# The per-group loads of the stacked query operand, from the DRAM scratch into q_st: which engine's queue issues them, and their place in the static schedule

A Trainium2 kernel in raw Bass, reviewed for correctness before it was run.

## The reference

~~~python
import numpy as np
import jax
import jax.numpy as jnp
def _softmax(x, axis=-1):
    return jax.nn.softmax(x, axis=axis)
def _gelu(x):
    return jax.nn.gelu(x, approximate=True)
def _silu(x):
    return jax.nn.silu(x)
def _sigmoid(x):
    return jax.nn.sigmoid(x)
def _layernorm(x, axis=-1, eps=1e-05):
    m = jnp.mean(x, axis=axis, keepdims=True)
    v = jnp.var(x, axis=axis, keepdims=True)
    return (x - m) / jnp.sqrt(v + eps)
def _scatter_add(tgt, idx, src, axis=0):
    return tgt.at[idx].add(src)
def _segment_sum(src, seg, n):
    return jax.ops.segment_sum(src, seg, n)
kernel_name = 'mk_decoder_postln_d1_seqx_r4_a68001'
def setup_inputs(seed: int=0):
    np.random.seed(seed)
    _w = jnp.asarray
    def _rec_inputs():
        import jax
        import jax.numpy as jnp
        _rk = jax.random.key(seed)
        x = -0.0002928 + 1 * jax.random.normal(jax.random.fold_in(_rk, 1), (16, 256, 256), jnp.float32)
        _lenS = 256 - jax.random.randint(jax.random.fold_in(_rk, 7), (16,), 0, max(1, 256 // 4) + 1, jnp.int32)
        _lenS2 = 256 - jax.random.randint(jax.random.fold_in(_rk, 8), (16,), 0, max(1, 256 // 4) + 1, jnp.int32)
        _ctx_1024P = jax.random.normal(jax.random.fold_in(_rk, 11), (16, 16, 256), jnp.float32)
        _ctx_1024c = jax.random.dirichlet(jax.random.fold_in(_rk, 511), 0.3 * jnp.ones((16,), jnp.float32), (16, 256))
        _ctx_1024t = jnp.einsum('bsk,bkd->bsd', _ctx_1024c, _ctx_1024P)
        _ctx_1024t = _ctx_1024t * jax.lax.rsqrt(jnp.mean(jnp.square(_ctx_1024t)) + 1e-12) * 0.953939
        ctx_1024 = -1.39393e-06 + 0.999914 * (_ctx_1024t + 0.3 * jax.random.normal(jax.random.fold_in(_rk, 611), (16, 256, 256), jnp.float32))
        _validS = jnp.arange(256)[None, :] < _lenS[:, None]
        _validS2 = jnp.arange(256)[None, :] < _lenS2[:, None]
        _causal = jnp.tril(jnp.ones((256, 256), dtype=bool))
        mask_BxS2_if1 = jnp.where(jnp.ones((16, 256), dtype=bool), 1, 0).astype(jnp.int32)
        return (x, ctx_1024, mask_BxS2_if1)
    x, ctx_1024, mask_BxS2_if1 = _rec_inputs()
    def _L0_attn_setup():
        import jax, jax.numpy as jnp
        import numpy as np
        D = 256
        D_FFN = 512
        CHUNK = 64
        def rms_norm(x, g, eps=1e-06):
            norm = jax.lax.rsqrt(jnp.mean(x * x, axis=-1, keepdims=True) + eps)
            return x * norm * g
        def bit_linear(x, w):
            x_scale = jnp.clip(jnp.max(jnp.abs(x), axis=-1, keepdims=True), 1e-05, None)
            x_q = jnp.clip(jnp.round(x / x_scale * 127.0), -128, 127)
            w_mean = jnp.mean(w)
            w_c = w - w_mean
            w_scale = jnp.clip(jnp.mean(jnp.abs(w_c)), 1e-05, None)
            w_q = jnp.clip(jnp.round(w_c / w_scale), -1, 1)
            y = jnp.einsum('bsi,oi->bso', x_q, w_q) * (w_scale * x_scale / 127.0)
            return y
        def chunked_scan(decay, value, chunk_size=CHUNK):
            b, s, d = decay.shape
            pad = (chunk_size - s % chunk_size) % chunk_size
            if pad > 0:
                decay = jnp.pad(decay, ((0, 0), (0, pad), (0, 0)), constant_values=1.0)
                value = jnp.pad(value, ((0, 0), (0, pad), (0, 0)), constant_values=0.0)
            n = (s + pad) // chunk_size
            dc = decay.reshape(b, n, chunk_size, d)
            vc = value.reshape(b, n, chunk_size, d)
            log_dc = jnp.log(jnp.clip(dc, 1e-10, None))
            cum_decay = jnp.exp(jnp.cumsum(log_dc, axis=2))
            weighted = vc / jnp.clip(cum_decay, 1e-10, None)
            intra = cum_decay * jnp.cumsum(weighted, axis=2)
            cd_t = jnp.moveaxis(cum_decay, 1, 0)
            in_t = jnp.moveaxis(intra, 1, 0)
            def step(state, inputs):
                cd_c, intra_c = inputs
                chunk_states = intra_c + cd_c * state[:, None, :]
                return (chunk_states[:, -1], chunk_states)
            init = jnp.zeros((b, d), dtype=decay.dtype)
            _, states = jax.lax.scan(step, init, (cd_t, in_t))
            states = jnp.moveaxis(states, 0, 1).reshape(b, n * chunk_size, d)
            return states[:, :s]
        def make_decay_bias(d):
            q = d // 4
            return jnp.concatenate([jnp.full((q,), -2.2, jnp.float32), jnp.zeros((2 * q,), jnp.float32), jnp.full((d - 3 * q,), 4.6, jnp.float32)])
        key = jax.random.key(seed)
        ks = jax.random.split(key, 7)
        b, s = (4, 1024)
        return {'x': jax.random.normal(ks[0], (b, s, D), jnp.float32), 'w_gate': jax.random.normal(ks[1], (D_FFN, D), jnp.float32) * 0.02, 'w_down': jax.random.normal(ks[2], (D, D_FFN), jnp.float32) * 0.02, 'w_a': jax.random.normal(ks[3], (D, D), jnp.float32) * 0.02, 'w_i': jax.random.normal(ks[4], (D, D), jnp.float32) * 0.02, 'w_v': jax.random.normal(ks[5], (D, D), jnp.float32) * 0.02, 'decay_bias': make_decay_bias(D), 'g_pre': jnp.ones((D,), jnp.float32), 'g_post': jnp.ones((D,), jnp.float32)}
    _L0_attn_all = _L0_attn_setup()
    _L0_attn_in = {k: v for k, v in _L0_attn_all.items() if k in ('w_gate', 'w_down', 'w_a', 'w_i', 'w_v', 'decay_bias', 'g_pre', 'g_post')}
    del _L0_attn_all
    def _L0_xattn_setup():
        import jax, jax.numpy as jnp
        import numpy as np
        B, S, E, H = (2, 512, 256, 16)
        D = E // H
        SCALE = 1.0 / np.sqrt(D)
        def rope_tables(seq_len, dim, dtype=jnp.float32):
            inv_freq = 1.0 / 10000.0 ** (jnp.arange(0, dim, 2, dtype=dtype) / dim)
            t = jnp.arange(seq_len, dtype=dtype)
            freqs = t[:, None] * inv_freq[None, :]
            emb = jnp.concatenate([freqs, freqs], axis=-1)
            return (jnp.cos(emb)[None, None], jnp.sin(emb)[None, None])
        def apply_rope(x, cos, sin):
            x2 = jnp.stack([-x[..., 1::2], x[..., 0::2]], axis=-1).reshape(x.shape)
            return x * cos + x2 * sin
        key = jax.random.key(seed)
        ks = jax.random.split(key, 12)
        std = 1.0 / np.sqrt(E)
        inp = {'query': jax.random.normal(ks[0], (B, S, E), jnp.float32), 'key': jax.random.normal(ks[1], (B, S, E), jnp.float32), 'value': jax.random.normal(ks[2], (B, S, E), jnp.float32), 'mask': jnp.ones((B, S), jnp.int32), 'Wq': jax.random.normal(ks[3], (E, E), jnp.float32) * std, 'bq': jax.random.normal(ks[4], (E,), jnp.float32) * std, 'Wk': jax.random.normal(ks[5], (E, E), jnp.float32) * std, 'bk': jax.random.normal(ks[6], (E,), jnp.float32) * std, 'Wv': jax.random.normal(ks[7], (E, E), jnp.float32) * std, 'bv': jax.random.normal(ks[8], (E,), jnp.float32) * std, 'Wo': jax.random.normal(ks[9], (E, E), jnp.float32) * std, 'bo': jax.random.normal(ks[10], (E,), jnp.float32) * std}
        return inp
    _L0_xattn_all = _L0_xattn_setup()
    _L0_xattn_in = {k: v for k, v in _L0_xattn_all.items() if k in ('Wq', 'bq', 'Wk', 'bk', 'Wv', 'bv', 'Wo', 'bo')}
    del _L0_xattn_all
    def _L0_ffn_setup():
        import jax, jax.numpy as jnp
        import numpy as np
        import math
        D_IN = 256
        FEATURES = (1024, 1024, 256)
        BATCH, SEQ = (8, 512)
        def _conn_dense(kernel_bool, x):
            w = jnp.where(kernel_bool, jnp.float32(1.0), jnp.float32(-1.0))
            return x @ w
        key = jax.random.key(seed)
        kx, kk0, kk1, kk2 = jax.random.split(key, 4)
        x = jax.random.normal(kx, (BATCH, SEQ, D_IN), dtype=jnp.float32)
        k0 = jax.random.randint(kk0, (2 * D_IN, FEATURES[0]), 0, 2).astype(jnp.bool_)
        k1 = jax.random.randint(kk1, (FEATURES[0], FEATURES[1]), 0, 2).astype(jnp.bool_)
        k2 = jax.random.randint(kk2, (FEATURES[1], FEATURES[2]), 0, 2).astype(jnp.bool_)
        s0 = jnp.asarray(1.0 / math.sqrt(2 * D_IN), dtype=jnp.float32)
        s1 = jnp.asarray(1.0 / math.sqrt(FEATURES[0]), dtype=jnp.float32)
        s2 = jnp.asarray(1.0 / math.sqrt(FEATURES[1]), dtype=jnp.float32)
        return {'x': x, 'k0': k0, 'k1': k1, 'k2': k2, 's0': s0, 's1': s1, 's2': s2}
    _L0_ffn_all = _L0_ffn_setup()
    _L0_ffn_in = {k: v for k, v in _L0_ffn_all.items() if k in ('k0', 'k1', 'k2', 's0', 's1', 's2')}
    del _L0_ffn_all
    return {'x': x, 'ctx_1024': ctx_1024, 'mask_BxS2_if1': mask_BxS2_if1, 'L0_attn_w_gate': _L0_attn_in['w_gate'], 'L0_attn_w_down': _L0_attn_in['w_down'], 'L0_attn_w_a': _L0_attn_in['w_a'], 'L0_attn_w_i': _L0_attn_in['w_i'], 'L0_attn_w_v': _L0_attn_in['w_v'], 'L0_attn_decay_bias': _L0_attn_in['decay_bias'], 'L0_attn_g_pre': _L0_attn_in['g_pre'], 'L0_attn_g_post': _L0_attn_in['g_post'], 'L0_xattn_Wq': _L0_xattn_in['Wq'], 'L0_xattn_bq': _L0_xattn_in['bq'], 'L0_xattn_Wk': _L0_xattn_in['Wk'], 'L0_xattn_bk': _L0_xattn_in['bk'], 'L0_xattn_Wv': _L0_xattn_in['Wv'], 'L0_xattn_bv': _L0_xattn_in['bv'], 'L0_xattn_Wo': _L0_xattn_in['Wo'], 'L0_xattn_bo': _L0_xattn_in['bo'], 'L0_ffn_k0': _L0_ffn_in['k0'], 'L0_ffn_k1': _L0_ffn_in['k1'], 'L0_ffn_k2': _L0_ffn_in['k2'], 'L0_ffn_s0': _L0_ffn_in['s0'], 'L0_ffn_s1': _L0_ffn_in['s1'], 'L0_ffn_s2': _L0_ffn_in['s2']}
def reference(x, ctx_1024, mask_BxS2_if1, L0_attn_w_gate, L0_attn_w_down, L0_attn_w_a, L0_attn_w_i, L0_attn_w_v, L0_attn_decay_bias, L0_attn_g_pre, L0_attn_g_post, L0_xattn_Wq, L0_xattn_bq, L0_xattn_Wk, L0_xattn_bk, L0_xattn_Wv, L0_xattn_bv, L0_xattn_Wo, L0_xattn_bo, L0_ffn_k0, L0_ffn_k1, L0_ffn_k2, L0_ffn_s0, L0_ffn_s1, L0_ffn_s2):
    import jax
    import jax.numpy as jnp
    def _L0_attn_ref(x, w_gate, w_down, w_a, w_i, w_v, decay_bias, g_pre, g_post):
        import jax, jax.numpy as jnp
        import numpy as np
        D = 256
        D_FFN = 512
        CHUNK = 64
        def rms_norm(x, g, eps=1e-06):
            norm = jax.lax.rsqrt(jnp.mean(x * x, axis=-1, keepdims=True) + eps)
            return x * norm * g
        def bit_linear(x, w):
            x_scale = jnp.clip(jnp.max(jnp.abs(x), axis=-1, keepdims=True), 1e-05, None)
            x_q = jnp.clip(jnp.round(x / x_scale * 127.0), -128, 127)
            w_mean = jnp.mean(w)
            w_c = w - w_mean
            w_scale = jnp.clip(jnp.mean(jnp.abs(w_c)), 1e-05, None)
            w_q = jnp.clip(jnp.round(w_c / w_scale), -1, 1)
            y = jnp.einsum('bsi,oi->bso', x_q, w_q) * (w_scale * x_scale / 127.0)
            return y
        def chunked_scan(decay, value, chunk_size=CHUNK):
            b, s, d = decay.shape
            pad = (chunk_size - s % chunk_size) % chunk_size
            if pad > 0:
                decay = jnp.pad(decay, ((0, 0), (0, pad), (0, 0)), constant_values=1.0)
                value = jnp.pad(value, ((0, 0), (0, pad), (0, 0)), constant_values=0.0)
            n = (s + pad) // chunk_size
            dc = decay.reshape(b, n, chunk_size, d)
            vc = value.reshape(b, n, chunk_size, d)
            log_dc = jnp.log(jnp.clip(dc, 1e-10, None))
            cum_decay = jnp.exp(jnp.cumsum(log_dc, axis=2))
            weighted = vc / jnp.clip(cum_decay, 1e-10, None)
            intra = cum_decay * jnp.cumsum(weighted, axis=2)
            cd_t = jnp.moveaxis(cum_decay, 1, 0)
            in_t = jnp.moveaxis(intra, 1, 0)
            def step(state, inputs):
                cd_c, intra_c = inputs
                chunk_states = intra_c + cd_c * state[:, None, :]
                return (chunk_states[:, -1], chunk_states)
            init = jnp.zeros((b, d), dtype=decay.dtype)
            _, states = jax.lax.scan(step, init, (cd_t, in_t))
            states = jnp.moveaxis(states, 0, 1).reshape(b, n * chunk_size, d)
            return states[:, :s]
        def make_decay_bias(d):
            q = d // 4
            return jnp.concatenate([jnp.full((q,), -2.2, jnp.float32), jnp.zeros((2 * q,), jnp.float32), jnp.full((d - 3 * q,), 4.6, jnp.float32)])
        h = rms_norm(x, g_pre)
        a = jax.nn.sigmoid(bit_linear(h, w_a) + decay_bias)
        i_gate = jax.nn.sigmoid(bit_linear(h, w_i))
        v = bit_linear(h, w_v)
        input_signal = jnp.sqrt(jnp.clip(1.0 - a * a, 1e-08, None)) * (i_gate * v)
        rec_out = chunked_scan(a, input_signal)
        ffn_out = bit_linear(jax.nn.silu(bit_linear(rms_norm(rec_out, g_post), w_gate)), w_down)
        return x + rec_out + ffn_out
    def _L0_xattn_ref(query, key, value, mask, Wq, bq, Wk, bk, Wv, bv, Wo, bo):
        import jax, jax.numpy as jnp
        import numpy as np
        B, S, E, H = (2, 512, 256, 16)
        D = E // H
        SCALE = 1.0 / np.sqrt(D)
        def rope_tables(seq_len, dim, dtype=jnp.float32):
            inv_freq = 1.0 / 10000.0 ** (jnp.arange(0, dim, 2, dtype=dtype) / dim)
            t = jnp.arange(seq_len, dtype=dtype)
            freqs = t[:, None] * inv_freq[None, :]
            emb = jnp.concatenate([freqs, freqs], axis=-1)
            return (jnp.cos(emb)[None, None], jnp.sin(emb)[None, None])
        def apply_rope(x, cos, sin):
            x2 = jnp.stack([-x[..., 1::2], x[..., 0::2]], axis=-1).reshape(x.shape)
            return x * cos + x2 * sin
        b, sq, _ = query.shape
        sk = key.shape[1]
        Q = (query @ Wq.T + bq).reshape(b, sq, H, D).transpose(0, 2, 1, 3)
        K = (key @ Wk.T + bk).reshape(b, sk, H, D).transpose(0, 2, 1, 3)
        V = (value @ Wv.T + bv).reshape(b, sk, H, D).transpose(0, 2, 1, 3)
        cos_q, sin_q = rope_tables(sq, D)
        cos_k, sin_k = rope_tables(sk, D)
        Q = apply_rope(Q, cos_q, sin_q)
        K = apply_rope(K, cos_k, sin_k)
        scores = jnp.einsum('bhqd,bhkd->bhqk', Q, K) * SCALE
        neg_inf = jnp.finfo(scores.dtype).min
        scores = jnp.where(mask[:, None, None, :] == 0, neg_inf, scores)
        attn = jax.nn.softmax(scores, axis=-1)
        out = jnp.einsum('bhqk,bhkd->bhqd', attn, V)
        out = out.transpose(0, 2, 1, 3).reshape(b, sq, E)
        return out @ Wo.T + bo
    def _L0_ffn_ref(x, k0, k1, k2, s0, s1, s2):
        import jax, jax.numpy as jnp
        import numpy as np
        import math
        D_IN = 256
        FEATURES = (1024, 1024, 256)
        BATCH, SEQ = (8, 512)
        def _conn_dense(kernel_bool, x):
            w = jnp.where(kernel_bool, jnp.float32(1.0), jnp.float32(-1.0))
            return x @ w
        h = jnp.concatenate([x, -x], axis=-1)
        h = s0 * _conn_dense(k0, h)
        h = jax.nn.relu(h) * 2
        h = s1 * _conn_dense(k1, h)
        h = jax.nn.relu(h) * 2
        h = s2 * _conn_dense(k2, h)
        return h
    x = _layernorm(x + _L0_attn_ref(x, L0_attn_w_gate, L0_attn_w_down, L0_attn_w_a, L0_attn_w_i, L0_attn_w_v, L0_attn_decay_bias, L0_attn_g_pre, L0_attn_g_post), axis=-1)
    x = _layernorm(x + _L0_xattn_ref(x, ctx_1024, ctx_1024, mask_BxS2_if1, L0_xattn_Wq, L0_xattn_bq, L0_xattn_Wk, L0_xattn_bk, L0_xattn_Wv, L0_xattn_bv, L0_xattn_Wo, L0_xattn_bo), axis=-1)
    x = _layernorm(x + _L0_ffn_ref(x, L0_ffn_k0, L0_ffn_k1, L0_ffn_k2, L0_ffn_s0, L0_ffn_s1, L0_ffn_s2), axis=-1)
    return x
_drawn_inputs = setup_inputs
def setup_inputs(seed=0):
    import zlib
    import numpy as np
    out = dict(_drawn_inputs(seed))
    spreads = {'L0_attn_g_pre': (1.0, 0.6), 'L0_attn_g_post': (1.0, 0.6)}
    factors = {'L0_attn_w_gate': 3.915,
     'L0_attn_w_down': 3.876,
     'L0_attn_w_a': 8.0,
     'L0_attn_w_i': 8.0,
     'L0_xattn_bq': 5.01,
     'L0_xattn_bk': 8.0}
    for name, (base, spread) in spreads.items():
        noise = np.random.default_rng([zlib.crc32(name.encode()), seed]).standard_normal(out[name].shape)
        drawn = base * np.exp(spread * noise) if base else spread * noise
        out[name] = jnp.asarray(drawn.astype(out[name].dtype))
    for name, factor in factors.items():
        out[name] = (out[name] * factor).astype(out[name].dtype)
    return out
~~~

## The kernel before

This version passed the check below.

Parts that the change does not touch are left out, as marked.

~~~python
from contextlib import ExitStack
import numpy as np
import concourse.bass as bass
from concourse import mybir
F32 = mybir.dt.float32
BF16 = mybir.dt.bfloat16
F16 = mybir.dt.float16
U8 = mybir.dt.uint8
I32 = mybir.dt.int32
ALU = mybir.AluOpType
ACT = mybir.ActivationFunctionType
AX = mybir.AxisListType
RADD = bass.bass_isa.ReduceOp.add
P = 128
NB, S, D = 16, 256, 256
H, DH = 16, 16
F_GATE = 512
F_FFN = 1024
CHUNK = 64
T = S
G = NB
NT = T // P
CT = D // P
HG = 4
NHG = H // HG
VW = 32
KT = F_FFN // P
KG = F_GATE // P
PARTS_Q = (0, 0, 1, 0, 2, 1)
PARTS_K = (0, 1, 0, 2, 0, 1)
R_MASK = len(PARTS_Q) * DH
R_MAX = R_MASK + 1
K_SCORE = R_MASK + 1
K_SHIFTED = R_MASK + 3
ROUND = 12582912.0
NEG = -3.3895313892515355e38
U_SCALE = 1e10
W1_SCALE = 1.0 / 16.0
CAP = 127.0 / 1e-5
TIMES = """
    w:gate V16.64 G47.05 | w:bias V83.5 | w:net V74.02 | loadx S60.34 | loadc S84.19 | scale A0 G9.76 V7.21
    stat1 G19.4 | round V10.37 | xqT P17.56 A17.72 | iv0 P27.85 A27.51 V28.47 | iv1 P27.78 A27.63 V28.7
    a P21.9 A20.75 | aT P26.56 A26.56 | sq A31.9 | ivT P31.41 V30.62 | cum V32.28 | recur V35.51
    rec P37.2 A43.51 V41.99 | max2 V43.41 | stat2 G47.97 | round2 V43.46 | rqT P47.98 A46.79
    gate0 P50.58 A47.73 V52.19 | gate1 P50.59 A53.16 V57.69 | stat3 G71.24 | round3 V58.45 | sqT0 P57.41 A55.1
    sqT1 P57.84 A56.17 | down P59.04 V64.12 | bn V64.44 G77.17 | x1 V66.09 | kv0 P32.27 A33.63 | kv1 P35.07 A44.41
    rotk G70.26 | krT P59.36 A61.3 V64.63 G86.77 | kput S46.94 | kget S74.29 | x1T P66.16 A66.57 | xb G110.54
    q P67.39 V66.93 | rotq G92.33 V67.01 | qrT P75.56 A72.73 V73.48 | qput S48.29 | qget S88.06
    score0 P89.3 V89.29 | score1 P90.76 V93.87 | score2 P95.49 V96.03 | score3 P99.31 V97.39 | score4 P100.88 V98.29
    score5 P103.28 V99.98 | score6 P104.73 V100.76 | score7 P105.41 V102.6 | max P106.34 A106.92 V110.99
    maxrow S92.77 | exp0.0 P111.72 A112.18 | exp0.1 P112.03 A113.38 | pv0 P115.58 | exp1.0 P114.28 A115.33
    exp1.1 P114.65 A117.11 | pv1 P116.95 A120.33 | exp2.0 P116.81 A118.25 | exp2.1 P120.22 A121.03 | pv2 P122.49
    exp3.0 P120.82 A121.53 | exp3.1 P121.44 A123.89 | pv3 P123.03 A124.28 | oTok P128.36 V126.43 | oT P133.3 A130.22
    wo P134.36 V130.45 | bn2 V131.67 G152.49 | x2 V136.5 | x2T P139.22 A140.63 V138.47
    l0_0 P140.45 A143.44 V140.55 | l0_1 P141.89 A149.55 V142.26 | l0_2 P143.46 A150.56 V145.8
    l0_3 P143.74 A150.74 V147.39 | l1_0.0 P149.67 | l1_0.1 P150.16 | l1_0.2 P150.48 | l1_0.3 P150.7 A151.34 V152.76
    l1_1.0 P153.81 | l1_1.1 P154.63 | l1_1.2 P155.78 | l1_1.3 P158.75 A157.36 V160.26 | l1_2.0 P159.39
    l1_2.1 P159.72 | l1_2.2 P162.1 | l1_2.3 P162.77 A161.98 V167.59 | l1_3.0 P163.6 | l1_3.1 P164.5 | l1_3.2 P166.43
    l1_3.3 P168.11 A171 V178.44 | l2.0 P186.87 | l2.1 P190.03 | l2.2 P192.09 | l2.3 P192.23 V190.41
    bn3 V225.06 G236.08 | out A233.07 | store S205.55
"""
BEGIN = [53.73 * g for g in range(G)]
ENGINES = ("PE", "ACT", "DVE", "POOL", "SP")
def times():
    table = {}
    for entry in TIMES.replace("\n", "|").split("|"):
        if entry.strip():
            step, *at = entry.split()
            table[step] = {ENGINES["PAVGS".index(t[0])]: float(t[1:]) for t in at}
    return table
AT = times()
def order(engine):
    steps = [(BEGIN[g] + at[engine], n, step, g)
             for n, (step, at) in enumerate(AT.items()) if engine in at
             for g in range(1 if step.startswith("w:") else G)]
    return [(step, g) for _, _, step, g in sorted(steps)]
A_ITEMS = {"xqT": ("ACT", "xqT"), "iv0": ("DVE", "iv0"), "iv1": ("DVE", "iv1"), "a": ("ACT", "a"),
           "aT": ("ACT", "aT"), "ivT": ("DVE", "ivT"), "rec": ("DVE", "rec"), "rqT": ("ACT", "rqT"),
           "gate0": ("ACT", "gate0"), "gate1": ("ACT", "gate1"), "sqT0": ("ACT", "sqT0"), "sqT1": ("ACT", "sqT1"),
           "down": ("DVE", "down"), "kv0": ("ACT", "kv0"), "kv1": ("ACT", "kv1"), "x1T": ("ACT", "x1T"),
           "q": ("DVE", "q"), "krT": ("DVE", "krT"), "qrT": ("DVE", "qrT"),
           "pv0": ("ACT", "pv1"), "pv2": ("ACT", "pv3")}
B_ITEMS = {**{f"score{u}": ("DVE", f"score{u}") for u in range(NT * NHG)}, "max": ("DVE", "max"),
           **{f"exp{i}.{c}": ("ACT", f"exp{i}.{c}") for i in range(NHG) for c in range(NT)},
           "oTok": ("DVE", "oTok"), "oT": ("ACT", "oT"), "wo": ("DVE", "wo"), "x2T": ("DVE", "x2T")}
C_ITEMS = {**{f"l0_{m}": ("DVE", f"l0_{m}") for m in range(KT // 2)},
           **{f"l1_{m}.0": ("DVE", f"l1_{m}.3") for m in range(KT // 2)}, "l2.0": ("DVE", "l2.3")}
class Ring:
    def __init__(self, items, full, free):
        self.full, self.free, self.where = full, free, {}
        until, n = [0.0] * len(full), [0] * len(full)
        for start, name, g in sorted((BEGIN[g] + AT[name]["PE"], name, g) for name in items for g in range(G)):
            engine, last = items[name]
            s = until.index(min(until))
            self.where[(name, g)] = (s, n[s])
            until[s] = BEGIN[g] + AT[last][engine]
            n[s] += 1
    def slot(self, g, name):
# ... lines 99 to 117 left out
class Own:
    def __init__(self, engine, sem):
        self.engine, self.sem, self.n = engine, sem, 0
    def mark(self, ins):
        self.n += 1
        ins.then_inc(self.sem, 1)
    def settle(self, ins=None):
        if ins is not None:
            self.mark(ins)
        self.engine.wait_ge(self.sem, self.n)
def build(nc, A, out):
    with ExitStack() as ctx:
        def sb(name, shape, dt):
            return ctx.enter_context(nc.sbuf_tensor(name, shape, dt))
        def sem(name):
            return ctx.enter_context(nc.semaphore(name))
# ... lines 134 to 137 left out
        bankA = [ctx.enter_context(nc.psum_tensor(f"bankA{i}", [P, 512], F32)) for i in range(2)]
        slotB = [ctx.enter_context(nc.psum_tensor(f"slotB{i}", [P, 1024], F32)) for i in range(2)]
        bankC = [ctx.enter_context(nc.psum_tensor(f"bankC{i}", [P, 512], F32)) for i in range(2)]
# ... lines 141 to 151 left out
        g_pre, g_post, bk, bq, bv, bo = (rows[:, i, :] for i in range(6))
        rope = sb("rope", [P, 2, NT, DH], F32)
        rbk = sb("rbk", [P, NT, D], F32)
        bo2 = sb("bo2", [P, D], F32)
# ... lines 156 to 166 left out
        xg = sb("xg", [P, NT, D], F32)
        xqT = sb("xqT", [P, CT, T], BF16)
        rqT = sb("rqT", [P, CT, T], BF16)
        iv = sb("iv", [P, NT, D], F32)
# ... lines 171 to 194 left out
        qpart = sb("qpart", [P, 3, CT, T], BF16)
        q_all = sb("q_st", [P, 2, H, T], BF16)
        k_all = sb("k_st", [P, 2, H, T], BF16)
        q_st = [q_all[:, i] for i in range(2)]
        k_st = [k_all[:, i] for i in range(2)]
        nmax = sb("nmax", [P, P], F32)
        m_hi = sb("m_hi", [NT * H, P], BF16)
# ... lines 202 to 232 left out
        scr = nc.dram_tensor("scr", [2, 2, 3, D, T], BF16).ap()
        mscr = nc.dram_tensor("mscr", [NB * S], BF16).ap()
        iva_in, gd_in, rows_in, kvw_in, ffn_in = (sem(n) for n in ("iva_in", "gd_in", "rows_in", "kvw_in", "ffn_in"))
        N_IVA, N_GD, N_ROWS, N_KVW, N_FFN = 3 * 16, 2 * 16, 3 * 16, 3 * 16, 5 * 16
        sum_asked, sum_done = sem("sum_asked"), sem("sum_done")
        consts, iva_s, gd_s, ffn_s, st_s, rbk_s = (sem(n) for n in ("consts", "iva_s", "gd_s", "ffn_s", "st_s", "rbk_s"))
        bvT_p, bvT_s, bo_p, bo_s, mask_out = (sem(n) for n in ("bvT_p", "bvT_s", "bo_p", "bo_s", "mask_out"))
        own_d, own_p, own_a = sem("own_d"), sem("own_p"), sem("own_a")
        ringA = Ring(A_ITEMS, [sem("a_full0"), sem("a_full1")], [sem("a_free0"), sem("a_free1")])
        ringB = Ring(B_ITEMS, [sem("b_full0"), sem("b_full1")], [sem("b_free0"), sem("b_free1")])
        ringC = Ring(C_ITEMS, [sem("c_full0"), sem("c_full1")], [sem("c_free0"), sem("c_free1")])
        x_in, c_in = count("x_in", 16), count("c_in", 16)
        xg_s, ssq1, mx1, np1, sc1, q1 = (count(n) for n in ("xg_s", "ssq1", "mx1", "np1", "sc1", "q1"))
        ig_s, sq_s, rec_s = count("ig_s", NT), count("sq_s"), count("rec_s")
        ssq2, mx2, np2, sc2, q2 = (count(n) for n in ("ssq2", "mx2", "np2", "sc2", "q2"))
        mx3, sc3, q3 = count("mx3"), count("sc3"), count("q3")
        mv_s, rstd_s, x1_s, xb_s = (count(n) for n in ("mv_s", "rstd_s", "x1_s", "xb_s"))
        kt_s, kh_s, kp1_s, kparts = (count(n) for n in ("kt_s", "kh_s", "kp1_s", "kparts"))
        qs_s, qr_s, qh_s, qparts = (count(n) for n in ("qs_s", "qr_s", "qh_s", "qparts"))
        kout, qout = count("kout", 16), count("qout", 16)
        kst_in, qst_in = count("kst_in", (len(PARTS_K) + 1) * 16), count("qst_in", len(PARTS_Q) * 16)
        mhi_s, max_in, pv_s = count("mhi_s"), count("max_in", 2 * NT * 16), count("pv_s", 2)
        mv2_s, rstd2_s, x2_s, xh_s = (count(n) for n in ("mv2_s", "rstd2_s", "x2_s", "xh_s"))
        h0h_s, h1h_s = count("h0h_s", KT // 2), count("h1h_s", KT // 2)
        mv3_s, rstd3_s, yn_s, out_s = count("mv3_s"), count("rstd3_s"), count("yn_s"), count("out_s", 16)
        x_v = A["x"].rearrange("(n p) d -> p n d", p=P)
        cT_v = A["ctxT"].rearrange("(c p) t -> p c t", p=P)
        out_v = out.rearrange("(n p) d -> p n d", p=P)
        def over_tokens(row):
            return row.unsqueeze(1).broadcast_to([P, NT, D])
        def heads(t):
            return t[:, :, :].rearrange("p n (h d) -> p n h d", d=DH)
        def flat(t):
            return t[:, :, :].rearrange("p a b -> p (a b)")
        cos_all = rope[:, 0, :, :].unsqueeze(2).broadcast_to([P, NT, H, DH])
        sin_all = [rope[:, 1, :, e::2].unsqueeze(2).broadcast_to([P, NT, H, DH // 2]) for e in range(2)]
        block = ctx.enter_context(nc.Block())
        @block.sync
        def _(sp):
            for i, name in enumerate(("waT", "wiT", "wvT")):
                sp.dma_start(w5s[i].rearrange("p (k n) -> p k n", n=D),
                             A[name].rearrange("(k p) n -> p k n", p=P)).then_inc(iva_in, 16)
            def loadx(g):
                if g >= 2:
                    sp.wait_ge(*x1_s.at(g - 2))
                sp.dma_start(x[g % 2][:, :, :], x_v[:, g * NT:(g + 1) * NT, :]).then_inc(x_in.sem, 16)
            def loadc(g):
                if g >= 2:
                    sp.wait_ge(*ringA.filled(g - 2, "kv1"))
                sp.dma_start(cT[g % 2][:, :, :], cT_v[:, :, g * T:(g + 1) * T]).then_inc(c_in.sem, 16)
            loadx(0)
            sp.dma_start(rows[:, :, :], A["rows"]).then_inc(rows_in, 16)
            sp.dma_start(rope[:, :, :, :], A["rope"]).then_inc(rows_in, 16)
            sp.dma_start(dbias[:, :], A["dbias"]).then_inc(rows_in, 16)
            sp.dma_start(w5s[3].rearrange("p (k n) -> p k n", n=F_GATE),
                         A["wgT"].rearrange("(k p) n -> p k n", p=P)).then_inc(gd_in, 16)
            sp.dma_start(w5s[4].rearrange("p (k n) -> p k n", n=D),
                         A["wdT"].rearrange("(k p) n -> p k n", p=P)).then_inc(gd_in, 16)
            sp.dma_start(w_kv[:, :, :], A["wkvT"].rearrange("(k p) n -> p k n", p=P)).then_inc(kvw_in, 16)
            loadc(0)
            sp.dma_start(w_q[:, :, :], A["wqT"].rearrange("(k p) n -> p k n", p=P)).then_inc(kvw_in, 16)
            sp.dma_start(w_o[:, :, :], A["woT"].rearrange("(k p) n -> p k n", p=P)).then_inc(kvw_in, 16)
            sp.dma_start(mask_s, A["mask"]).then_inc(ffn_in, 16)
            sp.dma_start(svec[:, :], A["svec"]).then_inc(ffn_in, 16)
            for k_8, name in ((k0_8, "k0"), (k1_8, "k1"), (k2_8, "k2")):
                sp.dma_start(k_8, A[name].rearrange("(k p) n -> p k n", p=P)).then_inc(ffn_in, 16)
            loadx(1)
            loadc(1)
            sp.wait_ge(ffn_s, 1)
            sp.dma_start(mscr.rearrange("(b s) -> b s", s=S), mneg).then_inc(mask_out, 16)
            def put(g, n, parts, made, gone):
                if g >= 2:
                    sp.wait_ge(*(kst_in, qst_in)[n].at(g - 2))
                sp.wait_ge(*made.at(g))
                sp.dma_start(scr[g % 2, n].rearrange("i (c p) t -> p (i c) t", p=P),
                             parts[:, :, :, :].rearrange("p i c t -> p (i c) t")).then_inc(gone.sem, 16)
            def kput(g):
                put(g, 0, kpart, kparts, kout)
            def qput(g):
                put(g, 1, qpart, qparts, qout)
            def stack(g, dst, n, which, arrived):
                for s, i in enumerate(which):
                    sp.dma_start(dst[DH * s:DH * (s + 1), :, :],
                                 scr[g % 2, n, i].rearrange("(h d) t -> d h t", d=DH)).then_inc(arrived.sem, 16)
            def kget(g):
                if g >= 2:
                    sp.wait_ge(*ringB.filled(g - 2, "exp3.1"))
                if g == 0:
                    sp.wait_ge(mask_out, 16)
                    sp.wait_ge(st_s, 1)
                sp.wait_ge(*kout.at(g))
                sp.dma_start(k_st[g % 2][R_MASK:R_MASK + 1, :, :],
                             mscr[g * T:(g + 1) * T].rearrange("(o t) -> o t", o=1)
                             .unsqueeze(1).broadcast_to([1, H, T])).then_inc(kst_in.sem, 16)
                stack(g, k_st[g % 2], 0, PARTS_K, kst_in)
            def qget(g):
                if g >= 2:
                    sp.wait_ge(*ringB.filled(g - 2, "exp3.1"))
                if g == 0:
                    sp.wait_ge(st_s, 1)
                sp.wait_ge(*qout.at(g))
                stack(g, q_st[g % 2], 1, PARTS_Q, qst_in)
            def maxrow(g):
                sp.wait_ge(*ringB.emptied(g, "max"))
                for r, m in ((R_MAX, m_hi), (R_MAX + 1, m_lo)):
                    for n in range(NT):
                        sp.dma_start(q_st[g % 2][r:r + 1, :, n * P:(n + 1) * P], m[n * H:(n + 1) * H, :])\
                          .then_inc(max_in.sem, 16)
            def store(g):
                sp.wait_ge(*yn_s.at(g))
                sp.dma_start(out_v[:, g * NT:(g + 1) * NT, :], x2[g % 2][:, :, :]).then_inc(out_s.sem, 16)
            def later(load):
                return lambda g: load(g + 2) if g + 2 < G else None
            steps = {"loadx": later(loadx), "loadc": later(loadc), "kput": kput, "kget": kget,
                     "qput": qput, "qget": qget, "maxrow": maxrow, "store": store}
            for step, g in order("SP"):
                steps[step](g)
            sp.wait_ge(*out_s.at(G - 1))
        @block.gpsimd
        def _(pool):
            own = Own(pool, own_p)
            pool.memset(ident[:, :], 0.0).then_inc(consts, 1)
            pool.memset(cst[:, 0:1], -ROUND)
            pool.memset(cst[:, 1:2], 1.0)
            pool.memset(half[:, :], -0.5)
            pool.wait_ge(consts, 1)
            pool.affine_select(out=ident[:, :], in_=ident[:, :], compare_op=ALU.not_equal, fill=1.0,
                               base=0, pattern=[[-1, P]], channel_multiplier=1).then_inc(consts, 1)
            pool.memset(nmax[:, :], 0.0)
            pool.memset(restart[:, :, :], 0.0)
            for i in range(2):
                ins = pool.memset(v_aug[i][:, :, :, :], 1.0)
            ins.then_inc(consts, 1)
            pool.wait_ge(rows_in, N_ROWS)
            bkh = over_tokens(bk).rearrange("p n (h d) -> p n h d", d=DH)
            rbh, t2h = heads(rbk), heads(kt2)
            pool.tensor_tensor(rbh, bkh, cos_all, ALU.mult)
            for e in range(2):
                ins = pool.tensor_tensor(t2h[:, :, :, e::2], bkh[:, :, :, 1 - e::2], sin_all[e], ALU.mult)
            own.settle(ins)
            pool.tensor_tensor(rbk[:, :, :], rbk[:, :, :], kt2[:, :, :], ALU.add).then_inc(rbk_s, 1)
            def all_sums(k, part):
                for i in range(2):
                    pool.wait_ge(sum_asked, 2 * k + i + 1)
                    pool.partition_all_reduce(wstat[:, 1 + 3 * i, part], wstat[:, 3 * i, part], P, RADD)\
                        .then_inc(sum_done, 1)
            def scale(g):
                pool.wait_ge(*x_in.at(g))
                if g >= 1:
# ... lines 382 to 436 left out
            def kparts_(g):
# ... lines 438 to 440 left out
                pool.tensor_tensor(kpart[:, 2], krest[:, :, :], kpart[:, 1], ALU.subtract).then_inc(kparts.sem, 1)
            def rotq(g):
                pool.wait_ge(*ringA.emptied(g, "q"))
                if g >= 1:
# ... lines 445 to 460 left out
            all_sums(0, slice(0, 3))
            steps = {"w:gate": lambda g: all_sums(1, slice(3, 5)), "scale": scale, "stat1": stat1, "stat2": stat2,
                     "stat3": stat3, "bn": norm1, "xb": xb, "rotk": rotk, "krT": kparts_, "rotq": rotq,
                     "bn2": norm2, "bn3": norm3}
            for step, g in order("POOL"):
                steps[step](g)
        @block.scalar
        def _(act):
# ... lines 469 to 472 left out
            act.wait_ge(rows_in, N_ROWS)
            def squares1(g):
                act.wait_ge(*x_in.at(g))
                for n in range(NT):
                    ins = act.activation(junk[:, 0, n, :], x[g % 2][:, n, :], ACT.Square, accum_out=st[g % 2][:, 0, n:n + 1])
                ins.then_inc(ssq1.sem, 1)
            def unround(g, name, dst):
                act.wait_ge(*ringA.filled(g, name))
                act.activation(dst, bankA[ringA.slot(g, name)][:, :], ACT.Identity, bias=neg_round)\
                   .then_inc(ringA.free_sem(g, name), 1)
            def input_gate(g, n):
# ... lines 484 to 488 left out
                act.activation(iv[:, n, :], bankA[ringA.slot(g, f"iv{n}")][:, 0:D], ACT.Sigmoid,
                               scale=st[g % 2][:, 6, n:n + 1]).then_inc(ig_s.sem, 1)
            def decay_raw(g):
                act.wait_ge(*sc1.at(g))
                act.wait_ge(*ringA.filled(g, "a"))
                for n in range(NT):
                    ins = act.activation(ya[:, n, :], bankA[ringA.slot(g, "a")][:, n * D:(n + 1) * D], ACT.Copy,
                                         scale=st[g % 2][:, 5, n:n + 1])
                ins.then_inc(ringA.free_sem(g, "a"), 1)
            def decay(g):
# ... lines 499 to 503 left out
            def complement(g):
                act.wait_ge(*ringA.emptied(g, "aT"))
                own.settle(act.activation(sq[:, :, :], av[:, :, :], ACT.Square))
                act.activation(sq[:, :, :], sq[:, :, :], ACT.Sqrt, scale=-1.0, bias=one1).then_inc(sq_s.sem, 1)
            def squares2(g):
                act.wait_ge(*ringA.filled(g, "rec"))
# ... lines 510 to 513 left out
            def gate(g, n):
# ... lines 515 to 517 left out
                act.activation(sg[:, n, :], bankA[ringA.slot(g, f"gate{n}")][:, :], ACT.Silu,
                               scale=st[g % 2][:, 15, n:n + 1]).then_inc(ringA.free_sem(g, f"gate{n}"), 1)
            def sqT_(g, k):
                if k == 0 and g >= 1:
                    act.wait_ge(*ringA.filled(g - 1, "down"))
                unround(g, f"sqT{k}", flat(sqT[:, 2 * k:2 * k + 2, :]))
            def kv(g, n):
                if n == 0 and g >= 1:
# ... lines 526 to 530 left out
                act.activation(kb[:, n, :], bank[:, 0:D], ACT.Copy)
                act.activation(v_aug[g % 2][:, n, :, 0:DH], bank[:, D:2 * D].rearrange("p (h d) -> p h d", d=DH),
                               ACT.Copy).then_inc(ringA.free_sem(g, f"kv{n}"), 1)
            def first_part(g, name, part, gone, done):
# ... lines 535 to 539 left out
            def x1T_(g):
                if g >= 1:
                    act.wait_ge(*ringA.filled(g - 1, "q"))
                act.wait_ge(*ringA.filled(g, "x1T"))
                act.activation(flat(x1T), bankA[ringA.slot(g, "x1T")][:, :], ACT.Copy)\
                   .then_inc(ringA.free_sem(g, "x1T"), 1)
            def max_high(g):
# ... lines 547 to 550 left out
            def exponentials(g, i, c):
# ... lines 552 to 557 left out
                act.activation(pr[i % 2][:, c, :, :].rearrange("p h s -> p (h s)"), slotB[ringB.slot(g, name)][:, :],
                               ACT.Exp, scale=DH ** -0.5).then_inc(ringB.free_sem(g, name), 1)
            def weighted(g, i):
                if i == 0 and g >= 1:
                    act.wait_ge(*ringB.filled(g - 1, "oTok"))
                act.wait_ge(*ringA.filled(g, f"pv{i}"))
                act.activation(oS[:, i:i + 2, :].rearrange("p h t -> p (h t)"), bankA[ringA.slot(g, f"pv{i}")][:, :],
                               ACT.Copy).then_inc(ringA.free_sem(g, f"pv{i}"), 1)
            def oT_(g):
                act.wait_ge(*ringB.filled(g, "oT"))
                act.activation(flat(oT), slotB[ringB.slot(g, "oT")][:, 0:512], ACT.Copy)\
                   .then_inc(ringB.free_sem(g, "oT"), 1)
            def x2_high(g):
                if g >= 1:
                    act.wait_ge(*ringC.filled(g - 1, f"l0_{KT // 2 - 1}"))
                act.wait_ge(*ringB.filled(g, "x2T"))
                act.activation(flat(xh), slotB[ringB.slot(g, "x2T")][:, 0:512], ACT.Copy).then_inc(xh_s.sem, 1)
            def layer_high(g, item, m, dst, done, later):
                if m == 0 and g >= 1:
                    act.wait_ge(*ringC.filled(g - 1, later))
                act.wait_ge(*ringC.filled(g, item))
                act.activation(flat(dst[:, 2 * m:2 * m + 2, :]), bankC[ringC.slot(g, item)][:, :], ACT.Relu)\
                   .then_inc(done.sem, 1)
            def finish(g):
                i = g % 2
                act.wait_ge(*rstd3_s.at(g))
                for n in range(NT):
                    ins = act.activation(x2[i][:, n, :], x2[i][:, n, :], ACT.Identity, scale=rstd3[i][:, n:n + 1],
                                         bias=nb3[i][:, n:n + 1])
                ins.then_inc(yn_s.sem, 1)
            steps = {"scale": squares1, "xqT": lambda g: unround(g, "xqT", flat(xqT)),
                     "iv0": lambda g: input_gate(g, 0), "iv1": lambda g: input_gate(g, 1), "a": decay_raw, "aT": decay,
                     "sq": complement, "rec": squares2, "rqT": lambda g: unround(g, "rqT", flat(rqT)),
                     "gate0": lambda g: gate(g, 0), "gate1": lambda g: gate(g, 1),
                     "sqT0": lambda g: sqT_(g, 0), "sqT1": lambda g: sqT_(g, 1),
                     "kv0": lambda g: kv(g, 0), "kv1": lambda g: kv(g, 1),
                     "krT": lambda g: first_part(g, "krT", kpart, kout, kh_s), "x1T": x1T_,
                     "qrT": lambda g: first_part(g, "qrT", qpart, qout, qh_s), "max": max_high,
                     "pv1": lambda g: weighted(g, 0), "pv3": lambda g: weighted(g, 2), "oT": oT_, "x2T": x2_high,
                     "out": finish}
            for i in range(NHG):
                for c in range(NT):
                    steps[f"exp{i}.{c}"] = lambda g, i=i, c=c: exponentials(g, i, c)
            for m in range(KT // 2):
                steps[f"l0_{m}"] = lambda g, m=m: layer_high(g, f"l0_{m}", m, h0h, h0h_s, f"l1_{KT // 2 - 1}.0")
                steps[f"l1_{m}.3"] = lambda g, m=m: layer_high(g, f"l1_{m}.0", m, h1h, h1h_s, "l2.0")
            for step, g in order("ACT"):
                steps[step](g)
        @block.tensor
        def _(pe):
            pe.wait_ge(consts, 2)
            pe.wait_ge(rows_in, N_ROWS)
            for c in range(CT):
                ins = pe.transpose(bankC[0][:, c * P:(c + 1) * P], bv[:, c * P:(c + 1) * P], ident[:, :])
            ins.then_inc(bvT_p, 1)
            pe.wait_ge(bvT_s, 1)
            pe.wait_ge(kvw_in, N_KVW)
            for c in range(CT):
                ins = pe.matmul(bankC[1][:, 0:D], bvT[:, c, :], w_o[:, c, :], start=c == 0, stop=c == CT - 1)
            ins.then_inc(bo_p, 1)
            def take(g, ring, name):
# ... lines 619 to 628 left out
            def projected(g, name, w, cols, xT, tiles):
                take(g, ringA, name)
                kt, width = xT.shape[1], cols[1] - cols[0]
                for i, n in enumerate(tiles):
                    for c in range(kt):
                        ins = pe.matmul(bankA[ringA.slot(g, name)][:, i * width:(i + 1) * width],
# ... lines 635 to 637 left out
            def xqT_(g):
                pe.wait_ge(*q1.at(g))
                transposed(g, "xqT", xg)
            def iv_(g, n):
                if n == 0 and g == 0:
                    pe.wait_ge(iva_s, 1)
                pe.wait_ge(*ringA.emptied(g, "xqT"))
                projected(g, f"iv{n}", w_iva, (0, 2 * D), xqT, [n])
            def a_(g):
                pe.wait_ge(*ringA.emptied(g, "xqT"))
                projected(g, "a", w_iva, (2 * D, 3 * D), xqT, [0, 1])
            def aT_(g):
                pe.wait_ge(*ringA.emptied(g, "a"))
# ... lines 651 to 692 left out
            def qrT_(g):
                pe.wait_ge(*qr_s.at(g))
                transposed(g, "qrT", qt1)
            def score(g, un):
                n, hg = divmod(un, NHG)
                if un == 0:
                    pe.wait_ge(*kst_in.at(g))
                    pe.wait_ge(*qst_in.at(g))
                take(g, ringB, f"score{un}")
                for j in range(HG):
                    h = hg * HG + j
                    ins = pe.matmul(slotB[ringB.slot(g, f"score{un}")][:, j * T:(j + 1) * T],
                                    q_st[g % 2][0:K_SCORE, h, n * P:(n + 1) * P], k_st[g % 2][0:K_SCORE, h, :],
                                    start=True, stop=True)
                ins.then_inc(ringB.full_sem(g, f"score{un}"), 1)
# ... lines 708 to 713 left out
            def shifted(g, i, c):
# ... lines 715 to 718 left out
                for j in range(HG):
                    h = i * HG + j
                    ins = pe.matmul(slotB[ringB.slot(g, name)][:, j * T:(j + 1) * T],
                                    k_st[g % 2][0:K_SHIFTED, h, c * P:(c + 1) * P], q_st[g % 2][0:K_SHIFTED, h, :],
                                    start=True, stop=True)
                ins.then_inc(ringB.full_sem(g, name), 1)
# ... lines 725 to 766 left out
            def layer0(g, m):
# ... lines 768 to 773 left out
                for e in range(2):
                    for i, (a, c) in enumerate((a, c) for c in range(CT) for a in (xh, xl)):
                        ins = pe.matmul(bankC[ringC.slot(g, name)][:, e * T:(e + 1) * T],
                                        w_0[:, c, (2 * m + e) * P:(2 * m + e + 1) * P], a[:, c, :],
# ... lines 778 to 792 left out
            def layer2(g, part):
# ... lines 794 to 802 left out
                if part == 3:
                    ins.then_inc(ringC.full_sem(g, "l2.0"), 1)
            steps = {"xqT": xqT_, "iv0": lambda g: iv_(g, 0), "iv1": lambda g: iv_(g, 1), "a": a_, "aT": aT_,
                     "ivT": ivT_, "rec": rec_, "rqT": rqT_, "gate0": lambda g: gate_(g, 0),
                     "gate1": lambda g: gate_(g, 1), "sqT0": lambda g: sqT_(g, 0), "sqT1": lambda g: sqT_(g, 1),
                     "down": down_, "kv0": lambda g: kv_(g, 0), "kv1": lambda g: kv_(g, 1), "krT": krT_, "x1T": x1T_,
                     "q": q_, "qrT": qrT_, "max": max_, "oTok": oTok_, "oT": oT_, "wo": wo_, "x2T": x2T_}
            for un in range(NT * NHG):
                steps[f"score{un}"] = lambda g, un=un: score(g, un)
            for i in range(NHG):
                for c in range(NT):
                    steps[f"exp{i}.{c}"] = lambda g, i=i, c=c: shifted(g, i, c)
                steps[f"pv{i}"] = lambda g, i=i: weighted(g, i)
            for m in range(KT // 2):
                steps[f"l0_{m}"] = lambda g, m=m: layer0(g, m)
                for part in range(4):
                    steps[f"l1_{m}.{part}"] = lambda g, m=m, part=part: layer1(g, m, part)
            for part in range(4):
                steps[f"l2.{part}"] = lambda g, part=part: layer2(g, part)
            for step, g in order("PE"):
                steps[step](g)
        @block.vector
        def _(dve):
            own = Own(dve, own_d)
            def ternary(k, arrived, part, size, dsts):
                dve.wait_ge(*arrived)
                mine = range(part.start, part.stop)
                for i in mine:
# ... lines 831 to 849 left out
                own.settle()
                for i, dst in zip(mine, dsts):
                    ins = dve.tensor_scalar(dst, w5s[i].rearrange("p (k n) -> p k n", n=dst.shape[2]), -ROUND, None,
                                            ALU.add)
                return ins
# ... lines 855 to 862 left out
            def network_weights(g):
# ... lines 864 to 880 left out
                dve.memset(q_all[R_MASK:R_MASK + 1, :, :, :], 1.0)
                dve.memset(k_all[R_MASK:R_MASK + 3, :, :, :], 1.0).then_inc(st_s, 1)
            def largest1(g):
                s = st[g % 2]
# ... lines 885 to 903 left out
            def signal(g):
                dve.wait_ge(*sq_s.at(g))
                dve.wait_ge(*ringA.filled(g, "ivT"))
                dve.scalar_tensor_tensor(flat(sq), flat(sq), 1e-4, bankA[ringA.slot(g, "ivT")][:, :], ALU.max, ALU.mult)\
                   .then_inc(ringA.free_sem(g, "ivT"), 1)
            def cumulative(g):
                own.settle(dve.tensor_scalar(av[:, :, :], av[:, :, :], 1e-10, None, ALU.max))
                own.settle(dve.tensor_scalar(restart[:, :, 0::CHUNK], av[:, :, 0::CHUNK], U_SCALE, None, ALU.mult))
                own.settle(dve.tensor_tensor_scan(flat(u), flat(av), flat(restart), 0.0, ALU.mult, ALU.max))
                dve.wait_ge(*ringA.emptied(g, "ivT"))
                own.mark(dve.scalar_tensor_tensor(u[:, :, :], u[:, :, :], 1.0, sq[:, :, :], ALU.min, ALU.mult))
# ... lines 915 to 956 left out
            def moments(src, bn_, mv_):
# ... lines 958 to 962 left out
                return ins
            def normalized(dst, src, mv_, rstd_):
                for n in range(NT):
                    ins = dve.tensor_scalar(dst[:, n, :], src[:, n, :], mv_[:, n, 0:1], rstd_[:, n:n + 1],
                                            ALU.subtract, ALU.mult)
                return ins
# ... lines 969 to 975 left out
            def k_parts(g):
                if g >= 1:
                    dve.wait_ge(*kparts.at(g - 1))
                dve.wait_ge(*kh_s.at(g))
                dve.tensor_tensor(flat(krest), bankA[ringA.slot(g, "krT")][:, :],
                                  kpart[:, 0].rearrange("p c t -> p (c t)"), ALU.subtract)\
                   .then_inc(ringA.free_sem(g, "krT"), 1)
                dve.wait_ge(*ringA.emptied(g, "krT"))
                dve.tensor_scalar(kpart[:, 1], krest[:, :, :], 1.0, None, ALU.mult).then_inc(kp1_s.sem, 1)
            def q_(g):
                dve.wait_ge(*ringA.filled(g, "q"))
                dve.tensor_tensor(qb[:, :, :], bankA[ringA.slot(g, "q")][:, :].rearrange("p (n d) -> p n d", d=D),
                                  over_tokens(bq), ALU.add).then_inc(ringA.free_sem(g, "q"), 1)
            def rotq(g):
                dve.wait_ge(*ringA.emptied(g, "q"))
                own.settle(dve.tensor_tensor(heads(qt1), heads(qb), cos_all, ALU.mult))
                dve.wait_ge(*qs_s.at(g))
                dve.tensor_tensor(qt1[:, :, :], qt1[:, :, :], qt2[:, :, :], ALU.add).then_inc(qr_s.sem, 1)
            def q_parts(g):
                if g >= 1:
                    dve.wait_ge(*qout.at(g - 1))
                dve.wait_ge(*qh_s.at(g))
                dve.tensor_tensor(flat(qrest), bankA[ringA.slot(g, "qrT")][:, :],
                                  qpart[:, 0].rearrange("p c t -> p (c t)"), ALU.subtract)\
                   .then_inc(ringA.free_sem(g, "qrT"), 1)
                dve.wait_ge(*ringA.emptied(g, "qrT"))
                own.settle(dve.tensor_scalar(qpart[:, 1], qrest[:, :, :], 1.0, None, ALU.mult))
                dve.tensor_tensor(qpart[:, 2], qrest[:, :, :], qpart[:, 1], ALU.subtract).then_inc(qparts.sem, 1)
# ... lines 1004 to 1045 left out
            def last_layer(g):
                dve.wait_ge(*ringC.filled(g, "l2.0"))
                dve.scalar_tensor_tensor(flat(x2[g % 2]), bankC[ringC.slot(g, "l2.0")][:, :], fsc[:, 5:6],
                                         flat(x2[g % 2]), ALU.mult, ALU.add).then_inc(ringC.free_sem(g, "l2.0"), 1)
            def moments3(g):
                dve.wait_ge(*ringC.emptied(g, "l2.0"))
# ... lines 1052 to 1073 left out
def kernel(**inputs):
# ... lines 1075 to 1097 left out
    aps = {n: nc.dram_tensor("in_" + n, v.shape, mybir.dt.from_np(v.dtype), kind="ExternalInput").ap()
           for n, v in arrays.items()}
    out = nc.dram_tensor("out", (NB * S, D), F32, kind="ExternalOutput").ap()
# ... lines 1101 to 1104 left out
~~~

## The change

The six DMAs that gather the query parts from `scr` into `q_st` were issued from the SP queue, behind the key loads and ahead of `maxrow`. They now go out from the Activation queue at the same nominal time, 88.06, so that SP has less to issue in the stretch before the scores. The `stack` helper moves out of the SP block and takes the engine as an argument. The waits before the loads and the semaphores they raise stay the same.

~~~diff
--- before.py
+++ after.py
@@ -44,9 +44,9 @@
     rec P37.2 A43.51 V41.99 | max2 V43.41 | stat2 G47.97 | round2 V43.46 | rqT P47.98 A46.79
     gate0 P50.58 A47.73 V52.19 | gate1 P50.59 A53.16 V57.69 | stat3 G71.24 | round3 V58.45 | sqT0 P57.41 A55.1
     sqT1 P57.84 A56.17 | down P59.04 V64.12 | bn V64.44 G77.17 | x1 V66.09 | kv0 P32.27 A33.63 | kv1 P35.07 A44.41
     rotk G70.26 | krT P59.36 A61.3 V64.63 G86.77 | kput S46.94 | kget S74.29 | x1T P66.16 A66.57 | xb G110.54
-    q P67.39 V66.93 | rotq G92.33 V67.01 | qrT P75.56 A72.73 V73.48 | qput S48.29 | qget S88.06
+    q P67.39 V66.93 | rotq G92.33 V67.01 | qrT P75.56 A72.73 V73.48 | qput S48.29 | qget A88.06
     score0 P89.3 V89.29 | score1 P90.76 V93.87 | score2 P95.49 V96.03 | score3 P99.31 V97.39 | score4 P100.88 V98.29
     score5 P103.28 V99.98 | score6 P104.73 V100.76 | score7 P105.41 V102.6 | max P106.34 A106.92 V110.99
     maxrow S92.77 | exp0.0 P111.72 A112.18 | exp0.1 P112.03 A113.38 | pv0 P115.58 | exp1.0 P114.28 A115.33
     exp1.1 P114.65 A117.11 | pv1 P116.95 A120.33 | exp2.0 P116.81 A118.25 | exp2.1 P120.22 A121.03 | pv2 P122.49
@@ -265,8 +265,12 @@
         def flat(t):
             return t[:, :, :].rearrange("p a b -> p (a b)")
         cos_all = rope[:, 0, :, :].unsqueeze(2).broadcast_to([P, NT, H, DH])
         sin_all = [rope[:, 1, :, e::2].unsqueeze(2).broadcast_to([P, NT, H, DH // 2]) for e in range(2)]
+        def stack(engine, g, dst, n, which, arrived):
+            for s, i in enumerate(which):
+                engine.dma_start(dst[DH * s:DH * (s + 1), :, :],
+                                 scr[g % 2, n, i].rearrange("(h d) t -> d h t", d=DH)).then_inc(arrived.sem, 16)
         block = ctx.enter_context(nc.Block())
         @block.sync
         def _(sp):
             for i, name in enumerate(("waT", "wiT", "wvT")):
@@ -309,12 +313,8 @@
             def kput(g):
                 put(g, 0, kpart, kparts, kout)
             def qput(g):
                 put(g, 1, qpart, qparts, qout)
-            def stack(g, dst, n, which, arrived):
-                for s, i in enumerate(which):
-                    sp.dma_start(dst[DH * s:DH * (s + 1), :, :],
-                                 scr[g % 2, n, i].rearrange("(h d) t -> d h t", d=DH)).then_inc(arrived.sem, 16)
             def kget(g):
                 if g >= 2:
                     sp.wait_ge(*ringB.filled(g - 2, "exp3.1"))
                 if g == 0:
@@ -323,16 +323,9 @@
                 sp.wait_ge(*kout.at(g))
                 sp.dma_start(k_st[g % 2][R_MASK:R_MASK + 1, :, :],
                              mscr[g * T:(g + 1) * T].rearrange("(o t) -> o t", o=1)
                              .unsqueeze(1).broadcast_to([1, H, T])).then_inc(kst_in.sem, 16)
-                stack(g, k_st[g % 2], 0, PARTS_K, kst_in)
-            def qget(g):
-                if g >= 2:
-                    sp.wait_ge(*ringB.filled(g - 2, "exp3.1"))
-                if g == 0:
-                    sp.wait_ge(st_s, 1)
-                sp.wait_ge(*qout.at(g))
-                stack(g, q_st[g % 2], 1, PARTS_Q, qst_in)
+                stack(sp, g, k_st[g % 2], 0, PARTS_K, kst_in)
             def maxrow(g):
                 sp.wait_ge(*ringB.emptied(g, "max"))
                 for r, m in ((R_MAX, m_hi), (R_MAX + 1, m_lo)):
                     for n in range(NT):
@@ -343,9 +336,9 @@
                 sp.dma_start(out_v[:, g * NT:(g + 1) * NT, :], x2[g % 2][:, :, :]).then_inc(out_s.sem, 16)
             def later(load):
                 return lambda g: load(g + 2) if g + 2 < G else None
             steps = {"loadx": later(loadx), "loadc": later(loadc), "kput": kput, "kget": kget,
-                     "qput": qput, "qget": qget, "maxrow": maxrow, "store": store}
+                     "qput": qput, "maxrow": maxrow, "store": store}
             for step, g in order("SP"):
                 steps[step](g)
             sp.wait_ge(*out_s.at(G - 1))
         @block.gpsimd
@@ -584,9 +577,16 @@
                 for n in range(NT):
                     ins = act.activation(x2[i][:, n, :], x2[i][:, n, :], ACT.Identity, scale=rstd3[i][:, n:n + 1],
                                          bias=nb3[i][:, n:n + 1])
                 ins.then_inc(yn_s.sem, 1)
-            steps = {"scale": squares1, "xqT": lambda g: unround(g, "xqT", flat(xqT)),
+            def qget(g):
+                if g >= 2:
+                    act.wait_ge(*ringB.filled(g - 2, "exp3.1"))
+                if g == 0:
+                    act.wait_ge(st_s, 1)
+                act.wait_ge(*qout.at(g))
+                stack(act, g, q_st[g % 2], 1, PARTS_Q, qst_in)
+            steps = {"qget": qget, "scale": squares1, "xqT": lambda g: unround(g, "xqT", flat(xqT)),
                      "iv0": lambda g: input_gate(g, 0), "iv1": lambda g: input_gate(g, 1), "a": decay_raw, "aT": decay,
                      "sq": complement, "rec": squares2, "rqT": lambda g: unround(g, "rqT", flat(rqT)),
                      "gate0": lambda g: gate(g, 0), "gate1": lambda g: gate(g, 1),
                      "sqT0": lambda g: sqT_(g, 0), "sqT1": lambda g: sqT_(g, 1),
~~~

## The check

The check is the build for the chip, then a run in the instruction-level simulator with its race detector on. The run must end, and the outputs must be finite and agree with the reference within bounds. The ways it can end:

A. it passes
B. a data race: two accesses to the same memory (SBUF, PSUM or DRAM) that nothing orders, a PSUM bank conflict among them
C. a semaphore race: a wait that different increments can meet, or an increment or clear that is not ordered with a wait and can change what the wait sees
D. deadlock or hang: instructions wait on each other for ever, whether the build finds the cycle, the simulator stops, or the run times out
E. NaN or inf turns up in an output or on the way
F. wrong values: finite, but they differ from the reference by more than the check allows
G. a read of memory that was never written or still holds another tile's data, or an access out of bounds
H. the build refuses the kernel: no space, an operand or instruction that the hardware rules do not allow, or a check of the builder such as low-precision accumulation
I. the chip stops the program with an error

## The review, before the run

The transfers, their addresses and their counts are unchanged; only the issuing queue moves. The risks are therefore a cycle through ACT, and any ordering that SP's program order used to supply.

**Deadlock on ACT (the place that deserves the least trust).** ACT now blocks at `act.wait_ge(*qout.at(g))`. Times below are relative to group g, with 53.73 per group.
- ACT reaches `qget(g)` at 88.06. Already past are `qrT(g)` 72.73, `out(g-3)` 71.88, `pv3(g-1)` 70.55, `l1_3.3(g-2)` 63.54, `x2T(g-1)` 86.90 and `kv0(g+1)` 87.36. Still to come are `l0_0(g-1)` 89.71, `rec(g+1)` 97.24 and `max(g)` 106.92.
- `qout(g)` needs SP to run `maxrow(g-1)` 39.04, `store(g-3)` 44.36, `kput(g)` 46.94 and `qput(g)` 48.29. `maxrow(g-1)` needs ACT `max(g-1)` at 53.19. `store(g-3)` needs ACT `out(g-3)`. Both precede `qget(g)`.
- `kput(g)` needs POOL `krT(g)` 86.77. `qput(g)` needs DVE `qrT(g)` 73.48, which sits behind DVE `rotq(g)` and so behind POOL `rotq(g)` 92.33. POOL's work up to there (`stat1(g+1)`, `stat3(g)`, `bn3(g-3)`, `bn(g)`) uses ACT results no later than `sqT1(g)`.
- DVE stops at `l0_0(g-1)` 86.82 if it wants ACT's high part, but that comes after `qrT(g)` 73.48.
- PE needs only to reach `qrT(g)` 75.56. The ring slots it takes until then are emptied on ACT by about 72.
- ACT's own work before `qget(g)` needs PE up to `kv0(g+1)` 86.0, and `score0(g)` is at 89.3. For `x2T(g-1)` it needs POOL `bn2(g-1)` 98.76, which does not depend on `qget(g)`.
- At g = 0, `st_s` comes from DVE `w:net` at 74.02, behind nothing that needs `q_st`.

No cycle found.

**q_st reuse.** Rows 0..95 are rewritten only after `ringB.filled(g - 2, "exp3.1")`, PE's last read of that half. `maxrow` writes rows 97 and 98, so the two queues touch disjoint partitions. `maxrow(g)` no longer has `qget(g)` ahead of it on SP. `kget(g)` still makes the same `exp3.1` wait at 74.29, and `emptied(g, "max")` is itself later than that on PE.

**scr.** The read waits for the full `qout.at(g)`. The rewrite in `qput(g+2)` waits for `qst_in.at(g)`. Neither relies on both DMAs sharing a queue. That matters because the Trainium skill's page "DMA: Bandwidth & Descriptors" says a shared queue does not order a read after an earlier DMA's write.

**qst_in counts.** Six DMAs of 16 make 96 per group, against `count("qst_in", len(PARTS_Q) * 16)`. `qget(g+1)` follows ACT's exponentials of g, hence PE's wait in `score(g)`. It also follows `qput(g+1)`, which SP issues after `maxrow(g)`. So the 96 of group g are complete before any of g+1 start. All increments still come from one queue.

**qout counts.** SP used to wait `qout.at(g)` itself before issuing `qput(g+1)`. Now `maxrow(g)` implies it, through `score(g)`, `qst_in(g)` and ACT's wait. DVE's `qout.at(g - 1)` wait in `q_parts` implies it again. Increments of two groups cannot mix.

**Initial rows.** Row 96 is set by `dve.memset(q_all[R_MASK:R_MASK + 1...` before `st_s`. Both `qget(0)` on ACT and `kget(0)` on SP keep `wait_ge(st_s, 1)`, so PE's first read is covered.

**Build.** `order("ACT")` now yields `qget` and ACT's `steps` has it; SP has it in neither. `scr`, `DH` and `stack` are in scope of both blocks, and `kget` passes `sp`. The DMAs are plain bf16 copies, which the same skill page allows from ACT. Each is 16 partitions by 16 runs of 512 bytes, far below the descriptor limit.

**Numerics.** The bytes and the arithmetic are unchanged.

Chances: A 94, B 1.5, C 1.5, D 2, E 0.2, F 0.3, G 0.2, H 0.2, I 0.1.

Forecast: A

## The result

The version passed the check. It also gave the right result on a Trainium2 chip.

## Why

The change moves six DMAs per group to the Activation queue and leaves their source, destination, waits and increments alone. Two things had to survive: progress on ACT, and whatever SP's program order had guaranteed. `TIMES` fixes each engine's order, and `Ring` also assigns PSUM slots from it; `qget` is in no ring's items, so its time only sorts ACT's steps.

**Progress.** Take times relative to group g.
- In ACT's stream, `qrT(g)` at 72.73 comes before `qget(g)` at 88.06. `qget(g)` waits at `act.wait_ge(*qout.at(g))`.
- `qout(g)` is raised by SP's `qput(g)`, after `sp.wait_ge(*made.at(g))`. That needs DVE's `q_parts(g)`, which waits on `qh_s`, the semaphore handed to ACT's earlier `first_part(g, "qrT", qpart, qout, qh_s)`.
- In PE's stream, `kv0(g+1)` at 86.0 comes before `score0(g)` at 89.3, where PE waits on `qst_in`. The last ACT steps before `qget(g)` are `x2T(g-1)` at 86.90 and `kv0(g+1)` at 87.36. Their PE producers, at 85.49 and 86.0, are both ahead of `score0(g)`.

So neither ACT nor PE waits for a step that lies behind the other's wait.

**Slips that would have closed a cycle (not run).**
- An ACT time below 72.73 puts `qget(g)` before `qrT(g)`. ACT would then wait for data that needs its own later step.
- A time just above 96.83 puts `qget(g)` behind ACT's `l0_2(g-1)`. That step waits for PE's `l0_2(g-1)` at 89.73, which follows `score0(g)` in PE's stream. ACT would hold `qst_in(g)` behind a fill that PE cannot reach until it gets `qst_in(g)`.

**Reuse of q_st.** The moved function keeps `act.wait_ge(*ringB.filled(g - 2, "exp3.1"))`, so the loads do not overtake PE's last reads of that half. `maxrow` used to follow `qget` on SP. It now follows `kget`, which makes the same `exp3.1` wait. The loads cover partitions 0 to 95 and `maxrow` covers 97 and 98, so the two queues write disjoint rows. Another guard overlaps this wait: ACT's own `exp3.1` step of g - 2, at 16.43, reads what PE's `exp3.1` wrote and precedes `qget(g)` in ACT's stream, so dropping the wait in the move need not have opened a race (not run).

**Reuse of scr.** The read follows the full `qout.at(g)`. The rewrite in `put` follows `(kst_in, qst_in)[n].at(g - 2)`. Both are semaphore waits and do not depend on which queue carries the transfer.

**Semaphore counts.** Each group adds 6 × 16 = 96 to `qst_in`, matching `len(PARTS_Q) * 16`. The loads of g + 1 need `qout(g+1)`. SP issues `qput(g+1)`, at 102.02, only after `maxrow(g)` at 92.77. `maxrow(g)` waits for `max`, which PE reaches after `score(g)` has met `qst_in.at(g)`. So the 96 of one group are complete before the next begin.

SP no longer waits on `qout.at(g)` itself. The same chain, together with `dve.wait_ge(*qout.at(g - 1))` in `q_parts`, keeps two groups' increments apart.

**First group.** Row 96 comes from `dve.memset(q_all[R_MASK:R_MASK + 1, :, :, :], 1.0)`, which lies outside the loaded rows. PE's first read of it is covered by the `st_s` wait in `qget` and again by the one in `kget`, through `kst_in`.

**What is not settled.** The run confirms the outcome and does not show which of the overlapping guards was needed. The bodies of `count`, `take`, `first_part`, `exponentials`, `kparts_` and POOL's `rotq` are not printed in full, so their waits are partly inferred from names and call sites. No time is shown, so whether the move helped is open.

## On a chip

A chip run of this version gave the right result, so what stays open is other timings and the speed. The Trainium skill's page "DMA: Bandwidth & Descriptors" says that DMAs from SP and ACT interleave on the same 16 engines and that only a full completion semaphore orders them. The code uses such waits for `scr` and `q_st`, but nothing shown measures the gain.

## The review in hindsight

The forecast of A was right. The deciding step was placing `qget(g)` in ACT's stream and checking that ACT's earlier work needs PE only "up to `kv0(g+1)` 86.0, and `score0(g)` is at 89.3". The two chains through `maxrow(g)` then closed the semaphore questions.

One bound is loose. The review says POOL's work up to `rotq(g)` "uses ACT results no later than `sqT1(g)`", and its list leaves out POOL's `krT(g)` and `rotq(g)` themselves. `kparts_` follows `kp1_s`, which DVE raises after `dve.wait_ge(*kh_s.at(g))`, and so needs ACT's `krT(g)` at 61.3. `rotq` needs the `q` projection of `x1T`, and so ACT's `x1T(g)` at 66.57. Both are still ahead of 88.06, so the conclusion stands.

The review also stopped at "No cycle found" without giving the range of positions that avoid one. The order of steps gives at least two edges, 72.73 and 96.83, which would have shown how much room the chosen time had.

## What to carry to other kernels

When a blocking DMA issue moves to another engine's in-order stream, list what that engine does before it and what the DMA's consumer does before its own wait. The new position must come after everything on that engine that feeds the DMA, and before anything that depends on the consumer passing its wait. Then list each guarantee the old queue's program order gave to the steps left behind, and find the semaphore wait that now gives it.
